# Two-stage cross-attention, rank-gated low-rank projection and quantised feed-forward over eight token tiles

A Trainium2 kernel in raw Bass, and a series of changes to it. Each change is traced through the code, then its result is given.

The kernel processes eight tiles of 128 tokens through a first cross-attention, a rank-gated projection, a multi-head attention and a feed-forward block, adding results into `resid`. The sync engine streams chunks through the four-slot `raw` ring from the ninth on, and the scalar engine and Pool split each weight chunk into a high and a low part, so that the tensor engine can form products as sums of partial matmuls. The vector engine computes layer-norm statistics, normalises, and combines PSUM results with `resid`. Eight PSUM banks and a few SBUF buffers such as `headT`, `score`, `norm` and `sq` are reused by successive stages. Each engine runs its own unrolled or looped program, and only explicit counting semaphores order one engine's reads and writes against another's.

## The inputs

The reference program's inputs, by name, type and shape:

~~~text
x: float32 [8, 128, 512]
ctx_4096: float32 [8, 128, 512]
mask_1x1xSxS2_ff0: float32 [1, 1, 128, 128]
L0_xattn_Wq: float32 [512, 512]
L0_xattn_bq: float32 [512]
L0_xattn_Wk: float32 [512, 512]
L0_xattn_bk: float32 [512]
L0_ffn_W: float32 [512, 512]
L0_ffn_b: float32 [512]
L0_ffn_A: float32 [64, 512]
L0_ffn_B: float32 [512, 64]
L0_ffn_gate_w: float32 [4, 512]
L0_ffn_gate_b: float32 [4]
L1_xattn_q_proj_w: float32 [4096, 512]
L1_xattn_k_proj_w: float32 [1024, 512]
L1_xattn_v_proj_w: float32 [1024, 512]
L1_xattn_o_proj_w: float32 [512, 4096]
L1_xattn_q_norm_w: float32 [128]
L1_xattn_k_norm_w: float32 [128]
L1_ffn_gate_w: int32 [512, 1792]
L1_ffn_gate_z: int32 [4, 1792]
L1_ffn_gate_s: float32 [4, 1792]
L1_ffn_up_w: int32 [512, 1792]
L1_ffn_up_z: int32 [4, 1792]
L1_ffn_up_s: float32 [4, 1792]
L1_ffn_down_w: int32 [1792, 512]
L1_ffn_down_z: int32 [14, 512]
L1_ffn_down_s: float32 [14, 512]
~~~

## The kernel

This version passes the check below. Parts that the changes do not touch are left out, as marked.

~~~python
from contextlib import ExitStack
import concourse.bass as bass
from concourse import mybir
F32 = mybir.dt.float32
F32R = mybir.dt.float32r
I32 = mybir.dt.int32
ALU = mybir.AluOpType
ACT = mybir.ActivationFunctionType
AX_X = mybir.AxisListType.X
P = 128
T = 8
HALF = T // 2
D = 512
KT = D // P
TOK = T * P
NKV = 8
REP = 4
RANKS = (8, 16, 32, 64)
RMAX = RANKS[-1]
NR = len(RANKS)
F = 1792
UNITS = F // P
EPS = 1e-5
SCALE0 = 1.0 / float(D) ** 0.5
SCALE1 = 1.0 / float(P) ** 0.5
RING = 4
FIRST = 8
WQ0, WKEY, WFFN, WVAL = 12, 16, 24, 28
WGRP = 36
STEPS = NKV * T
DONE = T + STEPS
BODY = 2 * T
def cross_attention_ffn(nc, x, ctx, ctxT, wk0, wq0, bqk, wkey, wffn, wval, agT, bTb, gate_b, norm_w, mask,
                        wqo, ffn_w, ffn_z, up_s, gd_s, out):
    with ExitStack() as stack:
        def sb(name, shape, dt=F32):
            return stack.enter_context(nc.sbuf_tensor(name, shape, dt))
        def sem(name):
            return stack.enter_context(nc.semaphore(name))
# ... lines 40 to 80 left out
        QUART = KT * TOK
# ... lines 82 to 93 left out
        UW = 3 * D
        GATE, UP, DOWN = (slice(k * D, (k + 1) * D) for k in range(3))
        def unit_raw(par, which):
            a = par * (2 * UW + D) + which * UW
            return kv[:, a:a + (D if which == 2 else UW)]
        accT = kv[:, 2 * QUART:3 * QUART].rearrange("p (c n) -> p c n", c=KT)
        def unit_w(par, part):
            return split[:, par, part * D:(part + 1) * D]
        def unit_h(par, part):
            a = (2 * par + part) * TOK
            return split[:, 2:4, :].rearrange("p b n -> p (b n)")[:, a:a + TOK]
        def wbuf(b, part):
            return split[:, b, part * KT * D:(part + 1) * KT * D].rearrange("p (m n) -> p m n", m=KT)
        ctxT_hi = split[:, 2, :].rearrange("p (m n) -> p m n", m=KT)
        ctxT_lo = split[:, 3, :].rearrange("p (m n) -> p m n", m=KT)
        KQ_BANK = (0, 1, 2, 3, 6, 7)
        PV_BANK = (2, 3, 4, 5)
        WQ_BUF, WO_BUF = (1, 2), (0, 3)
        def chunk_dst(c, part):
            if c < WQ0:
                k, h = c // 3, c % 3 - 1
                if h < 0:
                    return wbuf(0, part)[:, k, :]
                return (ctxT_hi, ctxT_lo)[part][:, k, h * D:(h + 1) * D]
            if c < WKEY:
                return wbuf(1, part)[:, c - WQ0, :]
            if c < WFFN:
                return wbuf((c - WKEY) // KT, part)[:, c % KT, :]
            if c < WVAL:
                return wbuf(0, part)[:, c - WFFN, :]
            if c < WGRP:
                return wbuf(1 - (c - WVAL) // KT, part)[:, c % KT, :]
            g, k = divmod(c - WGRP, 2 * KT)
            return wbuf((WQ_BUF if k < KT else WO_BUF)[g % 2], part)[:, k % KT, :]
        def chunk_raw(c):
            if c < FIRST:
                return kv[:, 3 * QUART + c * D:3 * QUART + (c + 1) * D]
            return raw[:, c % RING, :]
        p0T = (headT, prob)
        def as32(ap):
            return ap.bitcast(F32)
        def heads(ap):
            return ap.rearrange("p (h n) -> p h n", h=REP)
        def over(col, n):
            return col.unsqueeze(2).to_broadcast([P, col.shape[1], n])
        def tile(t):
            return slice(t * P, (t + 1) * P)
        def ln_buf(k, t):
            return raw[:, t % RING, :] if k == 3 else (headT, score)[t % 2][:]
        def ln_bank(k, t):
            return bank[(4, 5, 0, 1, 4, 5, 7, 0)[t] if k == 3 else 4 + t % 2]
        LN_GROUPS = ((0, HALF), (HALF, T - 1), (T - 1, T))
        bank = [stack.enter_context(nc.psum_tensor(f"bank{i}", [P, D], F32)) for i in range(8)]
# ... lines 147 to 236 left out
        block = stack.enter_context(nc.Block())
        def lo_done(eng, c):
            if isinstance(c, int) and c < WQ0 and c % 3:
                eng.wait_ge(s_loc, c - c // 3)
            elif isinstance(c, int) and c < WQ0:
                eng.wait_ge(s_lo, c // 3 + 1)
            else:
                eng.wait_ge(s_lo, c - WQ0 + KT + 1)
        def at(p, k):
            return k if p is None else BODY * p + k
        def unit_at(p, k):
            return k if p is None else 2 * p + k
        gate1 = (headT, sq)
        @block.sync
        def _(sp):
            def load(c, src):
                if c >= FIRST + RING:
                    lo_done(sp, c - RING)
                sp.dma_start(chunk_raw(c), src).then_inc(s_first[c] if c < FIRST else s_raw[c % RING], 16)
            for k in range(KT):
                load(3 * k, wk0[k])
                for h in range(2):
                    load(3 * k + 1 + h, ctxT[k, :, h * D:(h + 1) * D])
                if k in (1, 2):
                    half = slice(HALF * (k - 1), HALF * k)
                    sp.dma_start(resid[:, half, :], x[half].rearrange("b p d -> p b d")).then_inc(s_x[k - 1], 16)
            for dst, src in ((bias, bqk), (nw, norm_w), (mask_sb, mask), (gb, gate_b.to_broadcast([P, NR])),
                             (gds, gd_s)):
                sp.dma_start(dst[:], src).then_inc(s_small, 16)
            for c in range(WQ0, WGRP):
                w, c0 = [(w, c0) for w, c0 in ((wq0, WQ0), (wkey, WKEY), (wffn, WFFN), (wval, WVAL))
                         if c >= c0][-1]
                load(c, w[c - c0])
                if c == WKEY - 1:
                    sp.dma_start(ctxn, ctx.rearrange("b p d -> p b d")).then_inc(s_ctxn, 16)
                if c == WFFN - 1:
                    sp.wait_ge(s_pv0, T)
                    sp.dma_start(ag_sb, agT).then_inc(s_lora, 16)
                    sp.dma_start(btb_sb, bTb).then_inc(s_lora, 16)
            for k in range(2 * KT):
                load(WGRP + k, wqo[k])
            def next_group_chunk(i, p):
                c = WGRP + T + i
                lo_done(sp, WGRP + T + at(p, i) - RING)
                sp.dma_start(raw[:, c % RING, :], wqo[T + i if p is None else BODY * p + (T + i)]).then_inc(s_raw[c % RING], 16)
            with sp.Fori(0, STEPS // BODY - 1) as p:
                for j in range(BODY):
                    next_group_chunk(j, p)
            for i in range(STEPS - BODY, STEPS - T):
                next_group_chunk(i, None)
            def load_unit(i, par):
                for which, src in ((0, ffn_w[i]), (1, ffn_z[bass.ds(i, 1), :].to_broadcast([P, UW])),
                                   (2, up_s[bass.ds(i, 1), :].to_broadcast([P, D]))):
                    dst = unit_raw(par, which)
                    sp.dma_start(dst if which == 2 else dst.bitcast(I32), src).then_inc(s_uw[par], 16)
            for par in range(2):
                sp.wait_ge(s_c, T * -(-(par + 1) * (2 * UW + D) // TOK))
                load_unit(par, par)
            with sp.Fori(0, UNITS // 2 - 1) as p:
                for u in range(2):
                    sp.wait_ge(s_ud, 2 * p + u + 1)
                    sp.wait_ge(s_ul, 2 * p + u + 1)
                    load_unit(2 * p + u + 2, u)
            for t in range(T):
                sp.wait_ge(s_add, DONE + t + 1)
                sp.dma_start(out[t], resid[:, t, :]).then_inc(s_out, 16)
            sp.wait_ge(s_out, 16 * T)
        @block.gpsimd
        def _(pool):
# ... lines 306 to 312 left out
            def lo(c, n=None):
                pool.wait_ge(s_hi, (c if n is None else n) + 1)
                pool.tensor_tensor(chunk_dst(c, 1), chunk_raw(c), as32(chunk_dst(c, 0)),
                                   ALU.subtract).then_inc(s_lo, 1)
            def ln_rstd(k, h):
                n = 2 * k + h
                first, end = LN_GROUPS[h] if k == 3 else (HALF * h, HALF * (h + 1))
                cols, size = slice(first, end), end - first
                pool.wait_ge(s_ag, T * k + end)
                pool.tensor_tensor(veps[:, cols], mv[:, cols, 1], eps[:, 0:size], ALU.add).then_inc(s_ve, 1)
                pool.wait_ge(s_ve, n + 1)
                pool.tensor_tensor(rstd[:, cols], veps[:, cols], mhalf[:, 0:size], ALU.pow).then_inc(s_rstd, 1)
            def rms_of(par, n, s_in, s_mid, s_done):
                pool.wait_ge(s_in, n)
                pool.tensor_tensor(msq[:, par, :], ssq[:, par, :], eps[:, 0:REP], ALU.add).then_inc(s_mid, 1)
                pool.wait_ge(s_mid, n)
                pool.tensor_tensor(rms[:, par, :], msq[:, par, :], mhalf[:, 0:REP], ALU.pow).then_inc(s_done, 1)
            for k in range(2):
                lo(3 * k)
            ln_rstd(0, 0)
            lo(3 * 2)
            lo(3 * 3)
            ln_rstd(0, 1)
            for c in range(WQ0, WFFN):
                lo(c)
            for m in range(2 * T):
                rms_of(m % 2, m + 1, s_ks, s_km, s_kr)
                if m in (1, 2):
                    ln_rstd(1, m - 1)
                if T + 1 <= m < T + 1 + KT:
                    lo(WFFN + m - (T + 1))
            for c in range(WVAL, WVAL + 2 * KT):
                lo(c)
            for h in range(2):
                ln_rstd(2, h)
            for c in range(WGRP, WGRP + KT):
                lo(c)
            def up_scale(i, p):
                n, par = unit_at(p, i), i % 2
                pool.wait_ge(s_us, n + 1)
                pool.tensor_tensor(unit_raw(par, 0)[:, UP], unit_raw(par, 1)[:, UP], unit_raw(par, 2), ALU.mult)\
                    .then_inc(s_um, 1)
            def up_lo(i, p):
                n, par = unit_at(p, i), i % 2
                pool.wait_ge(s_uh, n + 1)
                pool.tensor_tensor(unit_w(par, 2), unit_raw(par, 0)[:, UP], as32(unit_w(par, 1)), ALU.subtract)\
                    .then_inc(s_ul, 1)
            def hidden_lo(i, p, h):
                n, par = unit_at(p, i), i % 2
                pool.wait_ge(s_hh, 2 * n + h + 1)
                pool.tensor_tensor(unit_h(par, 1)[:, h * D:(h + 1) * D], norm[:, h, :],
                                   as32(unit_h(par, 0)[:, h * D:(h + 1) * D]), ALU.subtract).then_inc(s_hl, 1)
            def gate_add(i, p, h):
                g = (score, prob)[h]
                pool.wait_ge(s_g0, 2 * (2 * unit_at(p, i) + h) + 2)
                pool.tensor_tensor(g[:], g[:], gate1[h][:], ALU.add).then_inc(s_ga, 1)
# ... lines 369 to 398 left out
            for j in range(STEPS - BODY, STEPS):
                step(j, None)
                if j == STEPS - 7:
                    up_scale(0, None)
                if j == STEPS - 5:
                    up_lo(0, None)
                    up_scale(1, None)
                if j == STEPS - 3:
                    up_lo(1, None)
                if j == STEPS - 4:
                    ln_rstd(3, 0)
            ln_rstd(3, 1)
            ln_rstd(3, 2)
            for h in range(2):
                gate_add(0, None, h)
            hidden_lo(0, None, 0)
# ... lines 415 to 417 left out
                    unit(u + 2, p)
            for i in range(UNITS - 2, UNITS):
                unit(i, None)
            hidden_lo(UNITS - 1, None, 1)
        @block.scalar
        def _(act):
            def hi(c, p=None):
                turn = (c - FIRST) // RING if p is None else (c - FIRST) // RING + p * (BODY // RING)
                if c < FIRST:
                    act.wait_ge(s_first[c], 16)
                else:
                    act.wait_ge(s_raw[c % RING], 16 * (turn + 1))
                act.activation(chunk_dst(c, 0), chunk_raw(c), ACT.Copy).then_inc(s_hi, 1)
            def ln_hi(k, t, keep=False):
                n = T * k + t
                act.wait_ge(s_xt, n + 1)
                src = ln_bank(k, t)[:].rearrange("p (m n) -> p m n", m=KT)
                if keep:
                    act.activation(xnT32[:, :, tile(t)], src, ACT.Copy)
                act.activation(xnT_hi[:, :, tile(t)], src, ACT.Copy).then_inc(s_xhi, 1)
            for c in range(WQ0):
                hi(c)
            for t in range(2):
                ln_hi(0, t)
            hi(WQ0)
            act.wait_ge(s_small, 80)
            for n in range(4 * KT):
                m, h = (n % (2 * KT)) // 2, n % 2
                is_q = n // (2 * KT)
                act.wait_ge(s_kq, n + 1)
                dst = (k0T, q0T)[is_q]
                act.activation(dst[:, m, h * D:(h + 1) * D], bank[KQ_BANK[n % 6]][:], ACT.Identity,
                               bias=bias[:, KT * (1 - is_q) + m:KT * (1 - is_q) + m + 1]).then_inc(s_kqe, 1)
                if n + 2 < T:
                    ln_hi(0, n + 2)
                if 1 <= n < KT:
                    hi(WQ0 + n)
                if 2 * KT <= n < 3 * KT:
                    hi(WKEY + n - 2 * KT)
            for c in range(WKEY + KT, WFFN):
                hi(c)
            p0 = norm[:].rearrange("p a n -> p (a n)")
            for b in range(T):
                act.wait_ge(s_nm0, b // HALF + 1)
                act.activation(p0[:, tile(b)], bank[4 + b // HALF][:, tile(b % HALF)], ACT.Exp,
                               bias=nmax[:, b:b + 1], scale=SCALE0, accum_out=rsum[:, b:b + 1]).then_inc(s_ex0, 1)
            for h in range(2):
                act.wait_ge(s_pt0, HALF * (h + 1))
                act.activation(p0T[h][:], bank[h][:], ACT.Copy).then_inc(s_pe0, 1)
            def squares(src, par, s_done):
                for h in range(REP):
                    done = act.activation(sq[:, tile(h)], src[:, tile(h)], ACT.Square, scale=float(P) ** -0.5,
                                          accum_out=ssq[:, par, h:h + 1])
                done.then_inc(s_done, 1)
            act.wait_ge(s_wqk, 1)
            for m in range(2 * T + 2):
                if m < 2 * T:
                    act.wait_ge(s_ka, m + 1)
                    if m >= 2:
                        act.wait_ge(s_kr, m - 1)
                    if m >= 1:
                        act.wait_ge(s_ks, m)
# ... lines 480 to 482 left out
                if m >= 2:
                    n = m - 2
                    act.wait_ge(s_kt, n + 1)
                    g0 = REP * (n // T)
                    act.activation(keyT.rearrange("p (g n) -> p g n", g=NKV)[:, g0:g0 + REP, tile(n % T)],
                                   heads(bank[2 + n % 2][:]), ACT.Copy, scale=wqk[:, 0:1]).then_inc(s_ke, 1)
                if T + 1 <= m < T + 1 + KT:
                    hi(WFFN + m - (T + 1))
            for c in range(WVAL, WVAL + KT):
                if c == WVAL:
                    act.wait_ge(s_ka, 2 * T)
                hi(c)
            for h in range(2):
                act.wait_ge(s_ht, HALF * (h + 1))
                act.activation(hmT[0:RMAX, h * D:(h + 1) * D], bank[4 + h][0:RMAX, :], ACT.Copy).then_inc(s_he, 1)
            act.wait_ge(s_w, T)
            for c in range(WVAL + KT, WGRP):
                hi(c)
            def copy_values(m):
                act.wait_ge(s_v, m + 1)
                vb, t = divmod(m, T)
                act.activation(val[:, t * NKV * P + vb * D:t * NKV * P + (vb + 1) * D], bank[6 + m % 2][:],
                               ACT.Copy).then_inc(s_ve1, 1)
# ... lines 506 to 511 left out
            def step(j, p):
                def valid(k):
                    return 0 <= k and (p is not None or k < STEPS)
# ... lines 515 to 521 left out
                if valid(j + 2):
                    act.wait_ge(s_b, at(p, j + 2) + 1)
                    act.activation(headT[:], bank[1][:], ACT.Copy).then_inc(s_qt, 1)
                if valid(j + 3):
                    act.wait_ge(s_a, at(p, j + 3) + 1)
                    squares(bank[0], 0, s_sq)
                if valid(j + 1):
                    act.wait_ge(s_d, at(p, j + 1) + 1)
                    act.activation(probT_hi[:], bank[3][:], ACT.Copy).then_inc(s_pt, 1)
                if valid(j + 2):
                    i = j + 2
# ... lines 533 to 540 left out
                    for c in range(WGRP + KT, WGRP + 2 * KT):
                        hi(c)
                if j >= 0 and (p is not None or j < STEPS - T):
                    if j % T == KT:
                        act.wait_ge(s_f, at(p, j - KT) + 1)
                    hi(WGRP + T + j, p)
                if valid(j + 1):
                    act.wait_ge(s_e, at(p, j + 1) + 1)
                    act.activation(aoT_hi[:], bank[6][:], ACT.Copy).then_inc(s_ah, 1)
            def up_hi(i, p):
                n, par = unit_at(p, i), i % 2
                act.wait_ge(s_um, n + 1)
                if i >= 2:
                    act.wait_ge(s_u, 2 * (n - 1))
                act.activation(unit_w(par, 1), unit_raw(par, 0)[:, UP], ACT.Copy).then_inc(s_uh, 1)
            for j in range(-3, 0):
                step(j, None)
# ... lines 558 to 562 left out
            for j in range(STEPS - BODY, STEPS):
                step(j, None)
                if j == STEPS - 6:
                    up_hi(0, None)
                if j == STEPS - 4:
                    up_hi(1, None)
                if j == STEPS - 3:
                    act.wait_ge(s_ri, STEPS)
                    act.activation(rsum[:, 0:1], rsum[:, 0:1], ACT.Silu)
            def gate_scale(i, p, h):
                n, par = unit_at(p, i), i % 2
                if h == 0:
                    act.wait_ge(s_gs, n + 1)
                for k in range(2):
                    act.wait_ge(s_gp, KT * (2 * n + h) + k + 1)
                    if i >= 1 and k == 0:
                        act.wait_ge(s_hm, 2 * (n - 1) + h + 1)
                    if i >= 1 and k == 1:
                        act.wait_ge(s_ga, 2 * (n - 1) + h + 1)
                    act.activation((score, prob)[h][:] if k == 0 else gate1[h][:], bank[k][:], ACT.Copy,
                                   scale=gate_s[:, par, k:k + 1]).then_inc(s_g0, 1)
            def silu(i, p, h):
                n = unit_at(p, i)
                act.wait_ge(s_gc, 2 * (2 * n + h + 1))
                act.activation((score, prob)[h][:], (score, prob)[h][:], ACT.Silu).then_inc(s_si, 1)
            def gate_scales(i, p):
                act.activation(gate_s[:, i % 2, :], gds[:, bass.ds(unit_at(p, i), 1), 0:KT], ACT.Copy)\
                    .then_inc(s_gs, 1)
            def down_scales(i, p):
                act.activation(down_s[:, i % 2, :], gds[:, bass.ds(unit_at(p, i), 1), KT:2 * KT], ACT.Copy)\
                    .then_inc(s_ds, 1)
            def hidden_hi(i, p, h):
                n, par = unit_at(p, i), i % 2
                act.wait_ge(s_hm, 2 * n + h + 1)
                if i >= 2:
                    act.wait_ge(s_dn, T * (n - 2) + HALF * (h + 1))
                act.activation(unit_h(par, 0)[:, h * D:(h + 1) * D], norm[:, h, :], ACT.Copy).then_inc(s_hh, 1)
            def unit(i, p):
                gate_scale(i, p, 0)
# ... lines 602 to 606 left out
                    gate_scales(i + 1, p)
                gate_scale(i, p, 1)
                hidden_hi(i, p, 0)
                if p is not None or i < UNITS - 1:
                    up_hi(i + 1, p)
                silu(i, p, 1)
            for t in range(HALF):
                ln_hi(3, t)
            gate_scales(0, None)
            gate_scale(0, None, 0)
            for t in range(HALF, T):
                ln_hi(3, t)
            silu(0, None, 0)
            down_scales(0, None)
# ... lines 621 to 632 left out
        def _(dve):
            def ln_tile_stats(t):
                dve.bn_stats(st[:, t, :], resid[:, t, :]).then_inc(s_st, 1)
            def ln_stats(k, h, first=None, end=None, done=0):
                first, end = HALF * h if first is None else first, HALF * (h + 1) if end is None else end
                for t in range(first + done, end):
                    ln_tile_stats(t)
                for t in range(first, end):
                    dve.wait_ge(s_st, T * k + t + 1)
                    dve.bn_aggr(mv[:, t, :], st[:, t, :]).then_inc(s_ag, 1)
            def ln_norm(k, t):
                n = T * k + t
                group = [h for h, (first, _) in enumerate(LN_GROUPS) if t >= first][-1] if k == 3 else t // HALF
                dve.wait_ge(s_rstd, 2 * k + group + 1)
                ring = RING if k == 3 else 2
                if n >= ring and not (k == 3 and t < ring):
                    dve.wait_ge(s_xt, n - ring + 1)
                dve.tensor_scalar(ln_buf(k, t), resid[:, t, :], mv[:, t, 0:1], rstd[:, t:t + 1],
                                  ALU.subtract, ALU.mult).then_inc(s_xn, 1)
            def ln_lo(k, t):
                n = T * k + t
                dve.wait_ge(s_xhi, n + 1)
                dve.tensor_tensor(xnT_lo[:, :, tile(t)], ln_bank(k, t)[:].rearrange("p (m n) -> p m n", m=KT),
                                  as32(xnT_hi[:, :, tile(t)]), ALU.subtract).then_inc(s_xlo, 1)
            def ctx_lo(c):
                dve.wait_ge(s_hi, c + 1)
                dve.tensor_tensor(chunk_dst(c, 1), chunk_raw(c), as32(chunk_dst(c, 0)), ALU.subtract)\
                    .then_inc(s_loc, 1)
            for k in range(KT):
                for h in range(2):
                    ctx_lo(3 * k + 1 + h)
                if k in (1, 2):
                    if k == 2:
                        ln_norm(0, 0)
                        ln_norm(0, 1)
                    dve.wait_ge(s_x[k - 1], 16)
                    ln_stats(0, k - 1)
            dve.wait_ge(s_small, 80)
            dve.tensor_tensor(wqk[:], nw[:, 0:1], nw[:, 1:2], ALU.mult).then_inc(s_wqk, 1)
            for t in range(T):
                ln_lo(0, t)
                if t + 2 < T:
                    ln_norm(0, t + 2)
            for h in range(2):
                cols = slice(HALF * h, HALF * (h + 1))
                dve.wait_ge(s_sc0, HALF * (h + 1))
                dve.tensor_reduce(rinv[:, cols], heads(bank[4 + h][:]), AX_X, ALU.max).then_inc(s_mx0, 1)
                dve.wait_ge(s_mx0, h + 1)
                dve.tensor_scalar(nmax[:, cols], rinv[:, cols], -SCALE0, None, ALU.mult).then_inc(s_nm0, 1)
            dve.wait_ge(s_nm0, 2)
            for h in range(2):
                cols = slice(HALF * h, HALF * (h + 1))
                dve.wait_ge(s_ex0, HALF * (h + 1))
                dve.reciprocal(rinv[:, cols], rsum[:, cols]).then_inc(s_ri0, 1)
            def key_norm(n):
                dve.wait_ge(s_kr, n + 1)
                if n == 0:
                    dve.wait_ge(s_pt0, T)
                if n >= 2:
                    dve.wait_ge(s_kt, n - 1)
                dve.tensor_tensor(heads(norm[:, n % 2, :]), heads(bank[6 + n % 2][:]), over(rms[:, n % 2, :], P),
                                  ALU.mult).then_inc(s_kn, 1)
            for b in range(T):
                if b % HALF == 0:
                    key_norm(b // HALF)
                dve.wait_ge(s_ri0, b // HALF + 1)
                dve.wait_ge(s_pv0, b + 1)
                dve.scalar_tensor_tensor(out=resid[:, b, :], in0=bank[PV_BANK[b % 4]][:], scalar=rinv[:, b:b + 1],
                                         in1=resid[:, b, :], op0=ALU.mult, op1=ALU.add).then_inc(s_at0, 1)
                if b == HALF - 1:
                    dve.wait_ge(s_at0, b + 1)
                    ln_stats(1, 0)
            for m in range(2, 2 * T + 1):
                if m == 2:
                    dve.wait_ge(s_at0, T)
                    ln_stats(1, 1)
                if 3 <= m < 3 + T:
                    ln_norm(1, m - 3)
                if m >= 3:
                    key_norm(m - 1)
                if m == 3:
                    dve.memset(hmT[RMAX:RMAX + 1, :], 1.0).then_inc(s_one, 1)
                if 5 <= m < 5 + T:
                    ln_lo(1, m - 5)
            for h in range(2):
                cols = slice(HALF * h, HALF * (h + 1))
                src = bank[6 + h][:, 0:HALF * (RMAX + NR)].rearrange("p (b n) -> p b n", b=HALF)
                dve.wait_ge(s_h, HALF * (h + 1))
                dve.tensor_copy(hs[:, cols, :], src[:, :, 0:RMAX])
                dve.tensor_tensor(sc[:, cols, :], src[:, :, RMAX:RMAX + NR],
                                  gb[:].unsqueeze(1).to_broadcast([P, HALF, NR]), ALU.add).then_inc(s_rt, 1)
            dve.wait_ge(s_rt, 2)
            dve.tensor_copy(pmax[:, :, 0], sc[:, :, 0]).then_inc(s_rt, 1)
            for r in range(1, NR):
                dve.wait_ge(s_rt, 2 + r)
                dve.tensor_tensor(pmax[:, :, r], pmax[:, :, r - 1], sc[:, :, r], ALU.max).then_inc(s_rt, 1)
            dve.wait_ge(s_rt, 2 + NR)
            dve.tensor_tensor(ind[:], pmax[:, :, 0:NR - 1],
                              pmax[:, :, NR - 1:NR].to_broadcast([P, T, NR - 1]), ALU.is_lt).then_inc(s_rt, 1)
            dve.wait_ge(s_rt, 3 + NR)
            for r in range(1, NR):
                rows = slice(RANKS[r - 1], RANKS[r])
# ... lines 735 to 748 left out
            def add_out(j, p):
                dve.wait_ge(s_f, at(p, j) + 1)
                dve.tensor_tensor(resid[:, j % T, :], bank[7][:], resid[:, j % T, :], ALU.add).then_inc(s_add, 1)
            def step(j, p):
                def valid(k):
                    return 0 <= k and (p is not None or k < STEPS)
# ... lines 755 to 760 left out
                if valid(j + 2):
# ... lines 762 to 764 left out
                    dve.scalar_tensor_tensor(out=heads(score[:]), in0=heads(bank[2][:]), scalar=SCALE1,
                                             in1=mask_sb[:].unsqueeze(1).to_broadcast([P, REP, P]),
                                             op0=ALU.mult, op1=ALU.add).then_inc(s_sm, 1)
                    dve.wait_ge(s_sm, at(p, i) + 1)
                    dve.tensor_reduce(nmax[:, 0:REP], heads(score[:]), AX_X, ALU.max, negate=True)\
# ... lines 770 to 775 left out
                    dve.wait_ge(s_rr, at(p, i) + 1)
                    dve.tensor_tensor(heads(norm[:, 0, :]), heads(bank[0][:]), over(rms[:, 0, :], P), ALU.mult)\
                        .then_inc(s_qn, 1)
                if valid(j + 2):
                    dve.wait_ge(s_ex, at(p, j + 2) + 1)
                    dve.reciprocal(rinv[:, 0:REP], rsum[:, 0:REP]).then_inc(s_ri, 1)
                if valid(j) and (p is not None or j < STEPS - 1):
                    add_out(j, p)
                if valid(j + 1):
                    dve.wait_ge(s_ah, at(p, j + 1) + 1)
                    dve.tensor_tensor(aoT_lo[:], bank[6][:], as32(aoT_hi[:]), ALU.subtract).then_inc(s_al, 1)
            for j in range(-3, 0):
                step(j, None)
            with dve.Fori(0, STEPS // BODY - 1) as p:
                for j in range(BODY):
                    step(j, p)
            def sub_up(i, p):
                n, par = unit_at(p, i), i % 2
                turn = n // 2 if p is None else p + i // 2
                dve.wait_ge(s_uw[par], 48 * (turn + 1))
                zero = unit_raw(par, 1)[:, UP]
                dve.tensor_tensor(zero, unit_raw(par, 0)[:, UP].bitcast(I32), zero.bitcast(I32), ALU.subtract)\
                    .then_inc(s_us, 1)
            def sub(par, cols, part, done):
                dve.tensor_tensor(unit_w(par, part), unit_raw(par, 0)[:, cols].bitcast(I32),
                                  unit_raw(par, 1)[:, cols].bitcast(I32), ALU.subtract).then_inc(done, 1)
            def sub_gate(i, p):
                if i >= 2:
                    dve.wait_ge(s_gp, 2 * KT * (unit_at(p, i) - 1))
                sub(i % 2, GATE, 0, s_ug)
            def sub_down(i, p):
                if i >= 2:
                    dve.wait_ge(s_dn, T * (unit_at(p, i) - 1))
                sub(i % 2, DOWN, 3, s_ud)
            for j in range(STEPS - BODY, STEPS):
# ... lines 811 to 816 left out
                if j == STEPS - 6:
                    sub_up(1, None)
                    sub_gate(1, None)
                if j == STEPS - HALF - 1:
                    dve.wait_ge(s_add, T + j + 1)
                    ln_stats(3, 0)
                if j == STEPS - 3:
                    lo_done(dve, WGRP + STEPS - 1)
                    for t in range(HALF):
                        ln_norm(3, t)
                    dve.wait_ge(s_add, T + STEPS - 2)
                    for t in range(HALF, T - 2):
                        ln_tile_stats(t)
            def gate_sum(i, p, h, k):
                n, par = unit_at(p, i), i % 2
                g = (score, prob)[h]
                dve.wait_ge(s_gp, KT * (2 * n + h) + k + 1)
                if k == 2:
                    dve.wait_ge(s_ga, 2 * n + h + 1)
                else:
                    dve.wait_ge(s_gc, 2 * (2 * n + h) + 1)
                dve.scalar_tensor_tensor(out=g[:], in0=bank[k][:], scalar=gate_s[:, par, k:k + 1], in1=g[:],
                                         op0=ALU.mult, op1=ALU.add).then_inc(s_gc, 1)
            def hidden_up(i, p, h):
                n = unit_at(p, i)
                dve.wait_ge(s_si, 2 * n + h + 1)
                dve.wait_ge(s_u, 2 * n + h + 1)
                if i >= 1:
                    dve.wait_ge(s_hl, 2 * (n - 1) + h + 1)
                dve.tensor_tensor(norm[:, h, :], (score, prob)[h][:], bank[6 + h][:], ALU.mult).then_inc(s_hm, 1)
            def add_down(i, p, h, c):
                if i < 0:
                    return
                n, dst, scale = unit_at(p, i), accT[:, c, h * D:(h + 1) * D], down_s[:, i % 2, c:c + 1]
                if h == 0 and c == 0:
                    dve.wait_ge(s_ds, n + 1)
                dve.wait_ge(s_dn, T * n + HALF * h + c + 1)
                if i == 0 and p is None:
                    dve.tensor_scalar(dst, bank[4 + c % 2][:], scale, None, ALU.mult).then_inc(s_acc, 1)
                else:
                    dve.scalar_tensor_tensor(out=dst, in0=bank[4 + c % 2][:], scalar=scale, in1=dst,
                                             op0=ALU.mult, op1=ALU.add).then_inc(s_acc, 1)
            def unit(i, p):
                sub_down(i, p)
# ... lines 861 to 867 left out
                        sub_up(i + 1, p)
                    hidden_up(i, p, h)
                    add_down(i - 1, p, h, 2)
                    add_down(i - 1, p, h, 3)
                    if h == 0 and more:
                        sub_gate(i + 1, p)
            ln_lo(3, 0)
            dve.wait_ge(s_add, T + STEPS - 1)
            ln_stats(3, 1, end=T - 1, done=2)
            for t in range(1, HALF):
                ln_lo(3, t)
            add_out(STEPS - 1, None)
            dve.wait_ge(s_add, T + STEPS)
            ln_stats(3, 1, first=T - 1)
            for t in range(HALF, T):
                ln_norm(3, t)
            for t in range(HALF, T):
                ln_lo(3, t)
                if t == HALF + 1:
                    gate_sum(0, None, 0, 2)
            gate_sum(0, None, 0, 3)
            hidden_up(0, None, 0)
            for k in range(2, KT):
# ... lines 891 to 901 left out
            for t in range(T):
                dve.wait_ge(s_ot, t + 1)
                dve.tensor_tensor(resid[:, t, :], bank[t % 4][:], resid[:, t, :], ALU.add).then_inc(s_add, 1)
        @block.tensor
        def _(pe):
            def three(dst, l_hi, l_lo, r_hi, r_lo, first, last):
                pe.matmul(dst, l_hi, r_hi, start=first, stop=False)
                pe.matmul(dst, l_hi, r_lo, start=False, stop=False)
                return pe.matmul(dst, l_lo, r_hi, start=False, stop=last)
            def ln_transpose(k, t):
                n = T * k + t
                pe.wait_ge(s_xn, n + 1)
                if k == 3 and t == T - 2:
                    pe.wait_ge(s_add, T + STEPS)
                elif k == 3 and t == T - 1:
                    pe.wait_ge(s_g0, 1)
                elif k == 3 and t >= HALF:
                    pe.wait_ge(s_xlo, n - 3)
                elif n >= 2 and not (k == 3 and t < HALF):
                    pe.wait_ge(s_xlo, n - 1)
                for m in range(KT):
                    done = pe.transpose(ln_bank(k, t)[:, tile(m)], ln_buf(k, t)[:, tile(m)], ident[:])
                done.then_inc(s_xt, 1)
            pe.wait_ge(s_const, 4)
            def kq0(n, k):
                m, h = (n % (2 * KT)) // 2, n % 2
                is_q = n // (2 * KT)
                r_hi, r_lo = ((ctxT_hi, ctxT_lo), (xnT_hi, xnT_lo))[is_q]
                done = three(bank[KQ_BANK[n % 6]][:], wbuf(is_q, 0)[:, k, tile(m)], wbuf(is_q, 1)[:, k, tile(m)],
                             r_hi[:, k, h * D:(h + 1) * D], r_lo[:, k, h * D:(h + 1) * D], k == 0, k == KT - 1)
                if k == KT - 1:
                    done.then_inc(s_kq, 1)
            for k in range(KT):
                for c in (3 * k, 3 * k + 2):
                    lo_done(pe, c)
                for n in range(6):
                    kq0(n, k)
                    if k == KT - 2 and n in (3, 5):
                        ln_transpose(0, n // 4)
                    if k == KT - 1:
                        ln_transpose(0, n + 2)
            for n in range(6, 4 * KT):
                if n == 2 * KT:
                    lo_done(pe, WKEY - 1)
                    pe.wait_ge(s_xlo, T)
                pe.wait_ge(s_kqe, n - 5)
                for k in range(KT):
                    kq0(n, k)
            pe.wait_ge(s_kqe, 4 * KT)
            for b in range(T):
                for m in range(KT):
                    done = pe.matmul(bank[4 + b // HALF][:, tile(b % HALF)], q0T[:, m, tile(b)], k0T[:, m, tile(b)],
                                     start=(m == 0), stop=(m == KT - 1))
                done.then_inc(s_sc0, 1)
            def keys(m):
                kb, t = divmod(m, T)
                if t == 0:
                    lo_done(pe, WKEY + KT * (kb + 1) - 1)
                if m >= 2:
                    pe.wait_ge(s_kn, m - 1)
                for k in range(KT):
                    done = three(bank[6 + m % 2][:], ctxT_hi[:, k, tile(t)], ctxT_lo[:, k, tile(t)],
                                 wbuf(kb, 0)[:, k, :], wbuf(kb, 1)[:, k, :], k == 0, k == KT - 1)
                done.then_inc(s_ka, 1)
            keys(0)
            p0 = norm[:].rearrange("p a n -> p (a n)")
            for b in range(T):
                pe.wait_ge(s_ex0, b + 1)
                pe.transpose(bank[b // HALF][:, tile(b % HALF)], p0[:, tile(b)], ident[:]).then_inc(s_pt0, 1)
            keys(1)
            pe.wait_ge(s_ctxn, 16)
            for b in range(T):
                pe.wait_ge(s_pe0, b // HALF + 1)
                if b >= 4:
                    pe.wait_ge(s_at0, b - 3)
                pe.matmul(bank[PV_BANK[b % 4]][:], p0T[b // HALF][:, tile(b % HALF)], ctxn[:, b, :],
                          start=True, stop=True).then_inc(s_pv0, 1)
            def dense(t):
                for k in range(KT):
                    three(bank[t % 4][:], xnT_hi[:, k, tile(t)], xnT_lo[:, k, tile(t)],
                          wbuf(0, 0)[:, k, :], wbuf(0, 1)[:, k, :], k == 0, False)
            for m in range(2, 2 * T + 2):
                if m < 2 * T:
                    keys(m)
                else:
                    if m == 2 * T:
                        lo_done(pe, WVAL - 1)
                    dense(m - 2 * T)
                if 4 <= m < 4 + T:
                    ln_transpose(1, m - 4)
                if m >= 2:
                    n = m - 2
                    if n == 0:
                        pe.wait_ge(s_at0, T)
                    pe.wait_ge(s_kn, n + 1)
                    if n >= 2:
                        pe.wait_ge(s_ke, n - 1)
                    for h in range(REP):
                        done = pe.transpose(bank[2 + n % 2][:, tile(h)], norm[:, n % 2, tile(h)], ident[:])
                    done.then_inc(s_kt, 1)
            pe.wait_ge(s_lora, 32)
            pe.wait_ge(s_xlo, 2 * T)
# ... lines 1004 to 1009 left out
            def routed(t):
                pe.matmul(bank[t % 4][:], hmT[:, tile(t)], btb_sb, start=False, stop=True).then_inc(s_w, 1)
            pe.wait_ge(s_ke, 2 * T)
            for t in range(2, HALF):
                dense(t)
            pe.wait_ge(s_rt, 3 + NR + NR - 1)
            for t in range(T):
                pe.transpose(bank[4 + t // HALF][0:RMAX, tile(t % HALF)], hs[:, t, :], ident[:]).then_inc(s_ht, 1)
            pe.wait_ge(s_he, 1)
            pe.wait_ge(s_one, 1)
            for t in range(HALF):
                routed(t)
            pe.wait_ge(s_he, 2)
            for t in range(HALF, T):
                pe.wait_ge(s_add, t - HALF + 1)
                dense(t)
                routed(t)
            def values(m):
                vb, t = divmod(m, T)
# ... lines 1029 to 1040 left out
            pe.wait_ge(s_xlo, 3 * T)
            pe.wait_ge(s_add, T)
            def step(j, p):
                def valid(k):
                    return 0 <= k and (p is not None or k < STEPS)
# ... lines 1046 to 1152 left out
            def unit(i, p):
                for h in range(2):
                    gate(i, p, h)
                    down(i - 1, p, h, (0, 1))
                    up(i, p, h)
                    down(i - 1, p, h, (2, 3))
# ... lines 1159 to 1184 left out
def _program(nc, shapes):
    args = {n: nc.dram_tensor(f"in_{n}_dram", s, d, kind="ExternalInput").ap() for n, s, d in shapes}
    args["out"] = nc.dram_tensor("out_0_dram", (T, P, D), F32, kind="ExternalOutput").ap()
    cross_attention_ffn(nc, **args)
# ... lines 1189 to 1193 left out
    def rows(w):
        return w.T
    def blocks(w, n):
        return w.reshape(-1, P, w.shape[1] // n, n).transpose(2, 0, 1, 3)
    def units(w):
        return w.reshape(KT, P, UNITS, P).transpose(2, 1, 0, 3).reshape(UNITS, P, D)
    def unit_rows(w):
        return w.reshape(KT, UNITS, P).transpose(1, 0, 2).reshape(UNITS, D)
# ... lines 1202 to 1233 left out
~~~

## The check

Each version is built for the chip and then run in the instruction-level simulator with its race detector on. The run must end, and the outputs must be finite and agree with the reference within bounds. A version can fail by a data race (a PSUM bank conflict among them), a semaphore race, a deadlock, NaN or inf, wrong values, a read of memory that it has not written, or a refusal by the build. The simulator fills memory that was never written with NaN and refuses most reads of bytes that still belong to an earlier tile.

## Change 1, to the kernel above

~~~diff
--- before.py
+++ after.py
@@ -974,15 +974,23 @@
                 pe.wait_ge(s_pe0, b // HALF + 1)
                 if b >= 4:
                     pe.wait_ge(s_at0, b - 3)
-                pe.matmul(bank[PV_BANK[b % 4]][:], p0T[b // HALF][:, tile(b % HALF)], ctxn[:, b, :],
+                pe.matmul(bank[b % 4][:], (headT, sq)[b // HALF][:, tile(b % HALF)], ctxn[:, b, :],
                           start=True, stop=True).then_inc(s_pv0, 1)
             def dense(t):
                 for k in range(KT):
                     three(bank[t % 4][:], xnT_hi[:, k, tile(t)], xnT_lo[:, k, tile(t)],
                           wbuf(0, 0)[:, k, :], wbuf(0, 1)[:, k, :], k == 0, False)
-            for m in range(2, 2 * T + 2):
+            for m in range(2 * T + 2):
                 if m < 2 * T:
-                    keys(m)
+                    kb, t = divmod(m, T)
+                    if t == 0:
+                        lo_done(pe, WKEY + KT * (kb + 1) - 1)
+                    if m >= 2:
+                        pe.wait_ge(s_kn, m - 1)
+                    for k in range(KT):
+                        done = three(bank[6 + m % 2][:], ctxT_hi[:, k, tile(t)], ctxT_lo[:, k, tile(t)],
+                                     wbuf(kb, 0)[:, k, :], wbuf(kb, 1)[:, k, :], k == 0, k == KT - 1)
+                    done.then_inc(s_ka, 1)
                 else:
                     if m == 2 * T:
                         lo_done(pe, WVAL - 1)
~~~

The change makes the tensor engine write the PV products to `bank[b % 4]` from `(headT, sq)`, and runs the key projection inline from `m = 0`, below the existing calls `keys(0)` and `keys(1)`. Two things are to be checked: whether the buffers and banks used by the PV matmul are those the other engines fill and read, and whether `s_ka` rises once per key tile.

The scalar engine runs `act.activation(p0T[h][:], bank[h][:], ACT.Copy).then_inc(s_pe0, 1)`: `bank[0]` goes to `headT` at count 1, `bank[1]` to `prob` at count 2. The tensor engine's `pe.wait_ge(s_pe0, b // HALF + 1)` asks for 1 while `b` is 0 to 3. For `b` = 0 it writes `bank[0]`, whose copy that count covers. For `b` = 1 it writes `bank[1]` at the same count of 1, while the second copy may still be reading `bank[1]`. A tensor-engine write and a scalar read then share one bank in all four quadrants, which the Trainium skill's page on PSUM calls a collision.

Further faults follow: `b` = 4 reads `sq`, which neither copy fills, and the vector engine still reads `bank[PV_BANK[b % 4]]`, bank 2 for `b` = 0, which the tensor engine now writes at `b` = 2. On the tensor engine both come behind `b` = 1.

`s_ka` rises in `keys(0)`, in `keys(1)` and sixteen times in the loop, 18 increments for 16 key tiles. The repeated tiles are issued after all eight products, so the unordered use of `bank[1]` comes first.

Verdict: it fails with a data race.

Result: the version failed with a data race.

~~~text
PsumBankConflict: PSUM bank conflict (core 0): PE WRITE(bank1) and the earlier Activation READ(bank1) both use PSUM bank 1, partitions 0-31, and nothing orders them: the earlier instruction is Activation instruction #58 and engine PE is only synchronized with Activation instructions through #57. Two engines may not access one 2048-byte PSUM bank within the same 32-partition quadrant at the same time, reads included and whether or not their bytes overlap (here partitions 0-127 on Activation and 0-127 on PE): the bank is one single-ported RAM per partition and the hardware does not arbitrate. On trn2 the NEFF runs to completion and NRT reports TRAINIUM_NC_ERROR_TYPE_PSUM_COLLISION (NRT_EXEC_COMPLETED_WITH_ERR, code 1004), a colliding read can return corrupted data and a colliding Activation or DVE write is mostly dropped; measured for every pairing of a PE write, an Activation read or write and a DVE read or write in one block, clean across quadrants and across banks. Order the two with a semaphore wait, or put them on different banks. (neuron-cc's scheduler fences such pairs, in a pass concourse does not run; Tile serializes the accesses to each PSUM bank.)
[cut]
~~~

## Change 2, to the kernel above

~~~diff
--- before.py
+++ after.py
@@ -448,10 +448,8 @@
                 dst = (k0T, q0T)[is_q]
                 act.activation(dst[:, m, h * D:(h + 1) * D], bank[KQ_BANK[n % 6]][:], ACT.Identity,
                                bias=bias[:, KT * (1 - is_q) + m:KT * (1 - is_q) + m + 1]).then_inc(s_kqe, 1)
-                if n + 2 < T:
-                    ln_hi(0, n + 2)
-                if 1 <= n < KT:
-                    hi(WQ0 + n)
+                if n < T:
+                    ln_hi(0, n)
                 if 2 * KT <= n < 3 * KT:
                     hi(WKEY + n - 2 * KT)
             for c in range(WKEY + KT, WFFN):
@@ -463,7 +461,7 @@
                                bias=nmax[:, b:b + 1], scale=SCALE0, accum_out=rsum[:, b:b + 1]).then_inc(s_ex0, 1)
             for h in range(2):
                 act.wait_ge(s_pt0, HALF * (h + 1))
-                act.activation(p0T[h][:], bank[h][:], ACT.Copy).then_inc(s_pe0, 1)
+                act.activation((headT, sq)[h][:], bank[6 + h][:], ACT.Copy).then_inc(s_pe0, 1)
             def squares(src, par, s_done):
                 for h in range(REP):
                     done = act.activation(sq[:, tile(h)], src[:, tile(h)], ACT.Square, scale=float(P) ** -0.5,
~~~

On the scalar engine the change runs `ln_hi(0, n)` for every `n < T` in the projection loop, drops that loop's `hi(WQ0 + n)` calls, and copies `bank[6 + h]` into `(headT, sq)`. Two things are to be checked: whether `hi` and `ln_hi(0, t)` run exactly once per `WQ0` chunk and tile, and whether `bank[6 + h]` holds the transposed `p0` at the copy.

Before the projection loop the scalar engine still runs `ln_hi(0, t)` for tiles 0 and 1, and `hi(WQ0)`. The loop then adds `ln_hi(0, n)` for `n` = 0 to 7, ten copies for eight tiles. The repeated `ln_hi(0, 0)` comes after `s_kq` reaches 1, and its own wait, `s_xt` at 1, is already met. On the tensor engine, the matmul raising `s_kq` to 1 is followed directly by `ln_transpose(0, 2)`, which writes `bank[4]` once `s_xn` is 3 and `s_xlo` is 1. `ln_norm(0, 2)` supplies the 3, and the first `ln_hi(0, 0)` and `ln_lo(0, 0)` supply the 1. Nothing orders those transposes against the second read of `bank[4]`.

Chunks 13 to 15 are never converted. That blocks only at `n` = 8: the tensor engine waits for `s_lo` at 8, Pool's `lo(13)` for `s_hi` at 14 with 13 reached, and the scalar engine for `s_kq` at 9.

The transposes of `p0` write `bank[b // HALF]`, banks 0 and 1, while `bank[6]` holds the output of `keys(0)`. That copy is wrong too, but follows all sixteen projections, so `bank[4]` breaks first.

Verdict: it fails with a data race.

Result: the version failed with a data race.

~~~text
PsumBankConflict: PSUM bank conflict (core 0): Activation READ(bank4) and the earlier PE WRITE(bank4) both use PSUM bank 4, partitions 0-31, and nothing orders them: the earlier instruction is PE instruction #69 and engine Activation is only synchronized with PE instructions through #65. Two engines may not access one 2048-byte PSUM bank within the same 32-partition quadrant at the same time, reads included and whether or not their bytes overlap (here partitions 0-127 on PE and 0-127 on Activation): the bank is one single-ported RAM per partition and the hardware does not arbitrate. On trn2 the NEFF runs to completion and NRT reports TRAINIUM_NC_ERROR_TYPE_PSUM_COLLISION (NRT_EXEC_COMPLETED_WITH_ERR, code 1004), a colliding read can return corrupted data and a colliding Activation or DVE write is mostly dropped; measured for every pairing of a PE write, an Activation read or write and a DVE read or write in one block, clean across quadrants and across banks. Order the two with a semaphore wait, or put them on different banks. (neuron-cc's scheduler fences such pairs, in a pass concourse does not run; Tile serializes the accesses to each PSUM bank.)
[cut]
~~~

## Change 3, to the kernel above

~~~diff
--- before.py
+++ after.py
@@ -1015,11 +1015,10 @@
             pe.wait_ge(s_rt, 3 + NR + NR - 1)
             for t in range(T):
                 pe.transpose(bank[4 + t // HALF][0:RMAX, tile(t % HALF)], hs[:, t, :], ident[:]).then_inc(s_ht, 1)
-            pe.wait_ge(s_he, 1)
+            pe.wait_ge(s_he, 2)
             pe.wait_ge(s_one, 1)
             for t in range(HALF):
                 routed(t)
-            pe.wait_ge(s_he, 2)
             for t in range(HALF, T):
                 pe.wait_ge(s_add, t - HALF + 1)
                 dense(t)
~~~

The change moves the tensor engine's wait for `s_he` at 2 from between the two `routed` loops to before the first, replacing the wait at 1. Two things are to be checked: whether the scalar engine can make its second `s_he` increment without any `s_w` from `routed`, and whether every `routed(t)` still follows the writes of the `hmT` columns and ones row it reads.

The scalar engine's copy loop holds one wait per half, `act.wait_ge(s_ht, HALF * (h + 1))`, so 4 and then 8, and raises `s_he` after each copy. Its `act.wait_ge(s_w, T)` stands behind that loop. The tensor engine issues all eight transposes that raise `s_ht` in one loop, with no wait between them, ahead of `pe.wait_ge(s_he, 2)`. The second increment therefore needs only work already issued. The `hi(c)` calls in front of the copies use chunks 28 to 31, whose ring slots are freed by `lo` of chunks 24 to 27, and `lo_done(pe, WVAL - 1)` has already waited for those. No `routed` call takes part.

The two copies write `hmT` columns 0 to 511 and 512 to 1023 in rows 0 to 63, each raising `s_he` on completion. The ones row, `hmT[RMAX:RMAX + 1, :]`, raises `s_one`. Counts 2 and 1 are both waited for before the first `routed(t)`, so all eight calls follow every write they read. The waits on `s_add` that guard bank reuse for tiles 4 to 7 stay in place.

Verdict: it passes the check.

Result: the version passed the check.

## Change 4, on top of change 3

~~~diff
--- before.py
+++ after.py
@@ -107,7 +107,6 @@
         ctxT_hi = split[:, 2, :].rearrange("p (m n) -> p m n", m=KT)
         ctxT_lo = split[:, 3, :].rearrange("p (m n) -> p m n", m=KT)
         KQ_BANK = (0, 1, 2, 3, 6, 7)
-        PV_BANK = (2, 3, 4, 5)
         WQ_BUF, WO_BUF = (1, 2), (0, 3)
         def chunk_dst(c, part):
             if c < WQ0:
@@ -129,7 +128,6 @@
             if c < FIRST:
                 return kv[:, 3 * QUART + c * D:3 * QUART + (c + 1) * D]
             return raw[:, c % RING, :]
-        p0T = (headT, prob)
         def as32(ap):
             return ap.bitcast(F32)
         def heads(ap):
@@ -335,10 +333,11 @@
             ln_rstd(0, 1)
             for c in range(WQ0, WFFN):
                 lo(c)
+            ln_rstd(1, 0)
             for m in range(2 * T):
                 rms_of(m % 2, m + 1, s_ks, s_km, s_kr)
-                if m in (1, 2):
-                    ln_rstd(1, m - 1)
+                if m == 1:
+                    ln_rstd(1, 1)
                 if T + 1 <= m < T + 1 + KT:
                     lo(WFFN + m - (T + 1))
             for c in range(WVAL, WVAL + 2 * KT):
@@ -463,13 +462,14 @@
                                bias=nmax[:, b:b + 1], scale=SCALE0, accum_out=rsum[:, b:b + 1]).then_inc(s_ex0, 1)
             for h in range(2):
                 act.wait_ge(s_pt0, HALF * (h + 1))
-                act.activation(p0T[h][:], bank[h][:], ACT.Copy).then_inc(s_pe0, 1)
+                act.activation((headT, sq)[h][:], bank[6 + h][:], ACT.Copy).then_inc(s_pe0, 1)
             def squares(src, par, s_done):
                 for h in range(REP):
                     done = act.activation(sq[:, tile(h)], src[:, tile(h)], ACT.Square, scale=float(P) ** -0.5,
                                           accum_out=ssq[:, par, h:h + 1])
                 done.then_inc(s_done, 1)
             act.wait_ge(s_wqk, 1)
+            act.wait_ge(s_pv0, T)
             for m in range(2 * T + 2):
                 if m < 2 * T:
                     act.wait_ge(s_ka, m + 1)
@@ -684,34 +684,25 @@
                 cols = slice(HALF * h, HALF * (h + 1))
                 dve.wait_ge(s_ex0, HALF * (h + 1))
                 dve.reciprocal(rinv[:, cols], rsum[:, cols]).then_inc(s_ri0, 1)
-            def key_norm(n):
-                dve.wait_ge(s_kr, n + 1)
-                if n == 0:
-                    dve.wait_ge(s_pt0, T)
-                if n >= 2:
-                    dve.wait_ge(s_kt, n - 1)
-                dve.tensor_tensor(heads(norm[:, n % 2, :]), heads(bank[6 + n % 2][:]), over(rms[:, n % 2, :], P),
-                                  ALU.mult).then_inc(s_kn, 1)
             for b in range(T):
-                if b % HALF == 0:
-                    key_norm(b // HALF)
                 dve.wait_ge(s_ri0, b // HALF + 1)
                 dve.wait_ge(s_pv0, b + 1)
-                dve.scalar_tensor_tensor(out=resid[:, b, :], in0=bank[PV_BANK[b % 4]][:], scalar=rinv[:, b:b + 1],
+                dve.scalar_tensor_tensor(out=resid[:, b, :], in0=bank[b % 4][:], scalar=rinv[:, b:b + 1],
                                          in1=resid[:, b, :], op0=ALU.mult, op1=ALU.add).then_inc(s_at0, 1)
-                if b == HALF - 1:
+                if b % HALF == HALF - 1:
                     dve.wait_ge(s_at0, b + 1)
-                    ln_stats(1, 0)
-            for m in range(2, 2 * T + 1):
-                if m == 2:
-                    dve.wait_ge(s_at0, T)
-                    ln_stats(1, 1)
+                    ln_stats(1, b // HALF)
+            dve.memset(hmT[RMAX:RMAX + 1, :], 1.0).then_inc(s_one, 1)
+            for m in range(2 * T + 1):
                 if 3 <= m < 3 + T:
                     ln_norm(1, m - 3)
-                if m >= 3:
-                    key_norm(m - 1)
-                if m == 3:
-                    dve.memset(hmT[RMAX:RMAX + 1, :], 1.0).then_inc(s_one, 1)
+                if m >= 1:
+                    n = m - 1
+                    dve.wait_ge(s_kr, n + 1)
+                    if n >= 2:
+                        dve.wait_ge(s_kt, n - 1)
+                    dve.tensor_tensor(heads(norm[:, n % 2, :]), heads(bank[6 + n % 2][:]), over(rms[:, n % 2, :], P),
+                                      ALU.mult).then_inc(s_kn, 1)
                 if 5 <= m < 5 + T:
                     ln_lo(1, m - 5)
             for h in range(2):
@@ -953,36 +944,32 @@
                     done = pe.matmul(bank[4 + b // HALF][:, tile(b % HALF)], q0T[:, m, tile(b)], k0T[:, m, tile(b)],
                                      start=(m == 0), stop=(m == KT - 1))
                 done.then_inc(s_sc0, 1)
-            def keys(m):
-                kb, t = divmod(m, T)
-                if t == 0:
-                    lo_done(pe, WKEY + KT * (kb + 1) - 1)
-                if m >= 2:
-                    pe.wait_ge(s_kn, m - 1)
-                for k in range(KT):
-                    done = three(bank[6 + m % 2][:], ctxT_hi[:, k, tile(t)], ctxT_lo[:, k, tile(t)],
-                                 wbuf(kb, 0)[:, k, :], wbuf(kb, 1)[:, k, :], k == 0, k == KT - 1)
-                done.then_inc(s_ka, 1)
-            keys(0)
             p0 = norm[:].rearrange("p a n -> p (a n)")
             for b in range(T):
                 pe.wait_ge(s_ex0, b + 1)
-                pe.transpose(bank[b // HALF][:, tile(b % HALF)], p0[:, tile(b)], ident[:]).then_inc(s_pt0, 1)
-            keys(1)
+                pe.transpose(bank[6 + b // HALF][:, tile(b % HALF)], p0[:, tile(b)], ident[:]).then_inc(s_pt0, 1)
             pe.wait_ge(s_ctxn, 16)
             for b in range(T):
                 pe.wait_ge(s_pe0, b // HALF + 1)
                 if b >= 4:
                     pe.wait_ge(s_at0, b - 3)
-                pe.matmul(bank[PV_BANK[b % 4]][:], p0T[b // HALF][:, tile(b % HALF)], ctxn[:, b, :],
+                pe.matmul(bank[b % 4][:], (headT, sq)[b // HALF][:, tile(b % HALF)], ctxn[:, b, :],
                           start=True, stop=True).then_inc(s_pv0, 1)
             def dense(t):
                 for k in range(KT):
                     three(bank[t % 4][:], xnT_hi[:, k, tile(t)], xnT_lo[:, k, tile(t)],
                           wbuf(0, 0)[:, k, :], wbuf(0, 1)[:, k, :], k == 0, False)
-            for m in range(2, 2 * T + 2):
+            for m in range(2 * T + 2):
                 if m < 2 * T:
-                    keys(m)
+                    kb, t = divmod(m, T)
+                    if t == 0:
+                        lo_done(pe, WKEY + KT * (kb + 1) - 1)
+                    if m >= 2:
+                        pe.wait_ge(s_kn, m - 1)
+                    for k in range(KT):
+                        done = three(bank[6 + m % 2][:], ctxT_hi[:, k, tile(t)], ctxT_lo[:, k, tile(t)],
+                                     wbuf(kb, 0)[:, k, :], wbuf(kb, 1)[:, k, :], k == 0, k == KT - 1)
+                    done.then_inc(s_ka, 1)
                 else:
                     if m == 2 * T:
                         lo_done(pe, WVAL - 1)
~~~

The change runs the first attention through banks 6, 7 and 0 to 3 with `(headT, sq)`, starts all key projection and normalisation after it, and moves `ln_rstd(1, 0)` before `rms_of`. Two things are to be checked: whether every `p0` transpose has read `norm` before the key normalisation writes it, and whether Pool's wait in `ln_rstd(1, 0)` depends on nothing that Pool issues later.

`p0` is a view of `norm`, and each of the eight transposes reads one `tile(b)` of it and raises `s_pt0`. The scalar copy for `h` = 1 waits for `s_pt0` at 8, then raises `s_pe0` to 2, which products 4 to 7 wait for. The vector engine takes `dve.wait_ge(s_pv0, b + 1)` up to 8 before entering `for m in range(2 * T + 1):`, where keys first write `norm`. That count carries all eight reads. The same count in `act.wait_ge(s_pv0, T)` keeps `squares` off `sq` until the products have read it, and key tiles 0 and 1 reuse banks 6 and 7 after the tensor engine has waited for `s_pe0` at 2.

Pool's `ln_rstd(1, 0)` waits for `s_ag` at 12: eight from the first norm, four from `ln_stats(1, 0)` after `b` = 3. Behind that stand `s_at0`, `s_pv0`, `s_pe0`, `s_pt0` and `s_ex0`. Before the exponentials the scalar engine converts chunks through 23, whose ring slots need `lo` through 19; Pool has issued `lo` through 23. The vector engine first waits on `s_kr` in the later key loop, so nothing points forward to `rms_of`.

Verdict: it passes the check.

Result: the version passed the check.

## Change 5, on top of change 4

~~~diff
--- before.py
+++ after.py
@@ -329,8 +329,8 @@
                 lo(3 * k)
             ln_rstd(0, 0)
             lo(3 * 2)
+            ln_rstd(0, 1)
             lo(3 * 3)
-            ln_rstd(0, 1)
             for c in range(WQ0, WFFN):
                 lo(c)
             ln_rstd(1, 0)
@@ -420,6 +420,13 @@
             hidden_lo(UNITS - 1, None, 1)
         @block.scalar
         def _(act):
+            act.dma_start(resid[:, 0:HALF, :], x[0:HALF].rearrange("b p d -> p b d")).then_inc(s_x[0], 16)
+            act.dma_start(resid[:, HALF:T, :], x[HALF:T].rearrange("b p d -> p b d")).then_inc(s_x[1], 16)
+            act.dma_start(bias[:], bqk).then_inc(s_small, 16)
+            act.dma_start(nw[:], norm_w).then_inc(s_small, 16)
+            act.dma_start(mask_sb[:], mask).then_inc(s_small, 16)
+            act.dma_start(gb[:], gate_b.to_broadcast([P, NR])).then_inc(s_small, 16)
+            act.dma_start(gds[:], gd_s).then_inc(s_small, 16)
             def hi(c, p=None):
                 turn = (c - FIRST) // RING if p is None else (c - FIRST) // RING + p * (BODY // RING)
                 if c < FIRST:
@@ -436,9 +443,6 @@
                 act.activation(xnT_hi[:, :, tile(t)], src, ACT.Copy).then_inc(s_xhi, 1)
             for c in range(WQ0):
                 hi(c)
-            for t in range(2):
-                ln_hi(0, t)
-            hi(WQ0)
             act.wait_ge(s_small, 80)
             for n in range(4 * KT):
                 m, h = (n % (2 * KT)) // 2, n % 2
@@ -447,10 +451,10 @@
                 dst = (k0T, q0T)[is_q]
                 act.activation(dst[:, m, h * D:(h + 1) * D], bank[KQ_BANK[n % 6]][:], ACT.Identity,
                                bias=bias[:, KT * (1 - is_q) + m:KT * (1 - is_q) + m + 1]).then_inc(s_kqe, 1)
-                if n + 2 < T:
-                    ln_hi(0, n + 2)
-                if 1 <= n < KT:
-                    hi(WQ0 + n)
+                if n < T:
+                    ln_hi(0, n)
+                if 2 <= n < 2 + KT:
+                    hi(WQ0 + n - 2)
                 if 2 * KT <= n < 3 * KT:
                     hi(WKEY + n - 2 * KT)
             for c in range(WKEY + KT, WFFN):
@@ -662,17 +666,15 @@
                 for h in range(2):
                     ctx_lo(3 * k + 1 + h)
                 if k in (1, 2):
-                    if k == 2:
-                        ln_norm(0, 0)
-                        ln_norm(0, 1)
                     dve.wait_ge(s_x[k - 1], 16)
                     ln_stats(0, k - 1)
             dve.wait_ge(s_small, 80)
             dve.tensor_tensor(wqk[:], nw[:, 0:1], nw[:, 1:2], ALU.mult).then_inc(s_wqk, 1)
-            for t in range(T):
-                ln_lo(0, t)
-                if t + 2 < T:
-                    ln_norm(0, t + 2)
+            for t in range(T + 1):
+                if t < T:
+                    ln_norm(0, t)
+                if t >= 1:
+                    ln_lo(0, t - 1)
             for h in range(2):
                 cols = slice(HALF * h, HALF * (h + 1))
                 dve.wait_ge(s_sc0, HALF * (h + 1))
@@ -927,10 +929,8 @@
                     lo_done(pe, c)
                 for n in range(6):
                     kq0(n, k)
-                    if k == KT - 2 and n in (3, 5):
-                        ln_transpose(0, n // 4)
                     if k == KT - 1:
-                        ln_transpose(0, n + 2)
+                        ln_transpose(0, n)
             for n in range(6, 4 * KT):
                 if n == 2 * KT:
                     lo_done(pe, WKEY - 1)
@@ -938,6 +938,8 @@
                 pe.wait_ge(s_kqe, n - 5)
                 for k in range(KT):
                     kq0(n, k)
+                if n < T:
+                    ln_transpose(0, n)
             pe.wait_ge(s_kqe, 4 * KT)
             for b in range(T):
                 for m in range(KT):
~~~

The change adds loads of `resid` and the small constants on the scalar engine's queue, and shifts the first layer norm's normalisation, transposes and copies later. Two things are to be checked: whether `s_x` at 16 and `s_small` at 80 mean that no write to those buffers is outstanding, and whether the new order of `ln_transpose(0, n)`, `ln_hi(0, n)` and `ln_lo(0, t)` has no circular wait.

The scalar queue now opens with two loads of `resid`, 16 each on `s_x[0]` and `s_x[1]`, and five constants, 80 on `s_small`. The sync engine keeps `sp.dma_start(resid[:, half, :], x[half].rearrange("b p d -> p b d")).then_inc(s_x[k - 1], 16)` and its five constant loads. Each half of `resid` is thus written by two DMAs on two queues with no wait between them; `s_x[0]` ends at 32 and `s_small` at 160.

By the Trainium skill's page on DMA, a 128-partition load posts one increment per engine as that engine's share lands. Eight engines finishing both loads make 16, so `dve.wait_ge(s_x[k - 1], 16)` can pass with the other eight shares missing and two writes outstanding. Equal bytes do not help `bn_stats`. `s_small` at 80 fails likewise, but the sync engine issues the constants after `resid`.

`ln_transpose(0, n)` needs `s_xn` at `n + 1` and, from `n` = 2, `s_xlo` at `n - 1`. That needs `ln_hi(0, n - 2)`, behind projection `n - 2`, already issued. `ln_norm(0, n)` needs `s_xt` at `n - 1`. Each of these waits points to a smaller index or to an earlier step of the same tile, and `ln_norm(0, t)`, which the vector engine issues ahead of `ln_lo(0, t - 1)`, waits on `s_xt` only for tiles through `t - 2`, so no circle forms; the double write decides.

Verdict: it fails with a data race.

Result: the version failed with a data race.

~~~text
RaceCondition: Single-core race (core 0)
WRITE(resid) without proper synchronization with prior op WRITE(resid) that updates x_loaded0 to 16, but this WRITE only waited on x_loaded0 >= 0. Both are SDMA packets (numbered per (queue, engine) ring, over the whole run, in the order their producers registered them): prior is packets on HWDGE queue of Activation (qActDynamicHW) engines 0,1,2,3,4,5,6,7,8,9,10,11,12,13,14,15 (#0 on engine 0); current is packets on HWDGE queue of SP (qSPDynamicHW) engines 0,1,2,3,4,5,6,7,8,9,10,11,12,13,14,15 (#6 on engine 0): different DMA queues, and nothing but a waited semaphore orders packets across queu [cut]
[cut]
~~~
